# A change to a kernel

A Trainium2 kernel in raw Bass. Each change is traced through the code before it is run; then its result is given, and at the end why.

## The inputs

From the reference program:

~~~python
kernel_name = 'mk_decoder_postln_d2_seqx_r4_9d2732'
~~~

The reference program's inputs, by name, type and shape:

~~~text
x: float32 [4, 512, 256]
ctx_512: float32 [4, 1601, 128]
L0_attn_in_proj_weight: float32 [768, 256]
L0_attn_in_proj_bias: float32 [768]
L0_attn_out_proj_weight: float32 [256, 256]
L0_attn_out_proj_bias: float32 [256]
L0_xattn_Wq: float32 [256, 256]
L0_xattn_bq: float32 [256]
L0_xattn_Wk: float32 [128, 256]
L0_xattn_bk: float32 [256]
L0_xattn_Wv: float32 [128, 256]
L0_xattn_bv: float32 [256]
L0_ffn_w_router: float32 [16, 256]
L0_ffn_gate_up_proj: float32 [16, 256, 1024]
L0_ffn_down_proj: float32 [16, 512, 256]
L0_ffn_w_gate: float32 [512, 256]
L0_ffn_w_up: float32 [512, 256]
L0_ffn_w_down: float32 [256, 512]
L1_attn_wq_w: float32 [256, 256]
L1_attn_wq_b: float32 [256]
L1_attn_wk_w: float32 [256, 256]
L1_attn_wk_b: float32 [256]
L1_attn_wv_w: float32 [256, 256]
L1_attn_wv_b: float32 [256]
L1_attn_wo_w: float32 [256, 256]
L1_attn_wo_b: float32 [256]
L1_xattn_Wq: float32 [256, 256]
L1_xattn_bq: float32 [256]
L1_xattn_Wk: float32 [128, 256]
L1_xattn_bk: float32 [256]
L1_xattn_Wv: float32 [128, 256]
L1_xattn_bv: float32 [256]
L1_xattn_Wo: float32 [256, 256]
L1_xattn_bo: float32 [256]
L1_ffn_Wq: float32 [256, 256]
L1_ffn_routers: float32 [255, 256]
L1_ffn_leaf_keys: float32 [256, 256]
L1_ffn_leaf_values: float32 [256, 256]
L1_ffn_Wout_w: float32 [256, 256]
L1_ffn_Wout_b: float32 [256]
~~~

## The kernel

This version passes the check below. Parts that the changes do not touch are left out, as marked.

~~~python
from contextlib import ExitStack
import numpy as np
import concourse.bass as bass
from concourse import mybir
F32 = mybir.dt.float32
BF16 = mybir.dt.bfloat16
I32 = mybir.dt.int32
ALU = mybir.AluOpType
ACT = mybir.ActivationFunctionType
AX = mybir.AxisListType.X
P = 128
B, L, D = 4, 512, 256
# ... lines 13 to 15 left out
KD = D // P
# ... lines 17 to 21 left out
BANK = 512
# ... lines 23 to 46 left out
class Tail:
    def __init__(self, env, c, name, banks, tiles, kc, behind=0, inputs=True, copied=False, slots=None, scaled=False):
        self.env, self.tiles, self.kc, self.banks, self.behind = env, tiles, kc, banks, behind
# ... lines 50 to 53 left out
        sb, sem = env.alloc(c)
# ... lines 55 to 79 left out
    def free(self, engine, sem, c, ring=None):
# ... lines 81 to 83 left out
    def pool_residual(self, pool, c, add):
        x = self.env.x
        for t in self.tiles(c):
            last = pool.tensor_tensor(x[:, t, :], x[:, t, :], add(t), ALU.add)
# ... lines 88 to 124 left out
    def dve_add(self, dve, c):
# ... lines 126 to 128 left out
        dve.tensor_tensor(r, r, self.x_chunk(c), ALU.add).then_inc(self.s_r, 1)
    def dve_sum(self, dve, c, biased=True):
# ... lines 131 to 134 left out
        dve.tensor_tensor(self.r[:, c % self.ring, :, :], self.ps(1, c).rearrange("p (t n) -> p t n", t=self.tc),
                          self.x_chunk(c), ALU.add).then_inc(self.s_r, 1)
    def dve_stats(self, dve, c, ready=None):
# ... lines 138 to 146 left out
        dve.tensor_scalar(self.ve[:, u, :], self.mv[:, u, :, 1], EPS, None, ALU.add).then_inc(self.s_ve, 1)
# ... lines 148 to 151 left out
    def dve_apply(self, dve, c):
        u = c % self.ring
        dve.wait_ge(self.s_rstd, c + 1)
        for i, t in enumerate(self.tiles(c)):
# ... lines 156 to 163 left out
    def act_apply(self, act, c):
        u = c % self.ring
        act.wait_ge(self.s_nm, c + 1)
        for i, t in enumerate(self.tiles(c)):
# ... lines 168 to 173 left out
    def pe_out(self, pe, c):
        pe.wait_ge(self.s_xn, c + 1)
        self.free(pe, self.s_xT, c, self.slots[2])
        for i, t in enumerate(self.tiles(c)):
# ... lines 178 to 188 left out
class LastChunk:
    HALVES = 2
    def __init__(self, env, tail, sem, c):
        self.env, self.tail, self.c = env, tail, c
# ... lines 193 to 207 left out
    def of(self, h):
# ... lines 209 to 246 left out
    def dve_stats(self, dve, h):
        tail, u = self.tail, self.of(h)
        dve.wait_ge(self.s_proj, h + 1)
        dve.wait_ge(tail.s_xb, self.c + 1)
        dve.tensor_tensor(tail.r[:, 0, u, :], self.proj(h).rearrange("p (t n) -> p t n", t=self.n), self.x(h),
                          ALU.add).then_inc(self.s_r, 1)
# ... lines 253 to 260 left out
        dve.tensor_scalar(tail.ve[:, 0, u], tail.mv[:, 0, u, 1], EPS, None, ALU.add).then_inc(self.s_ve, 1)
    def pool_rstd(self, pool, h):
        tail, u = self.tail, self.of(h)
        pool.wait_ge(self.s_ve, h + 1)
        pool.tensor_tensor(tail.rstd[:, 0, u], tail.ve[:, 0, u], self.env.mhalf[:, 0:self.n], ALU.pow).then_inc(self.s_rstd, 1)
    def dve_apply(self, dve, h):
        tail = self.tail
        dve.wait_ge(self.s_rstd, h + 1)
        for i, t in enumerate(self.ts[h]):
# ... lines 270 to 273 left out
    def pe_out(self, pe, h):
        pe.wait_ge(self.s_xn, h + 1)
        for i, t in enumerate(self.ts[h]):
# ... lines 277 to 283 left out
def slot_runs(slots):
    runs = []
    for i, j in enumerate(slots):
# ... lines 287 to 293 left out
class Split:
    def __init__(self, env, c, name, width, bias, dst, slots, ring, rope=None, width_of=None, homes=None):
        self.env, self.width, self.bias, self.dst, self.rope, self.ring = env, width, bias, dst, rope, ring
# ... lines 297 to 300 left out
        sb, sem = env.alloc(c)
# ... lines 302 to 333 left out
    def dve_rot(self, dve, n, full, ps_a, ps_b):
# ... lines 335 to 339 left out
        dve.scalar_tensor_tensor(self.ta[:, u, :], ps_a, ba, self.rope(n)[0], ALU.add, ALU.mult)
        dve.scalar_tensor_tensor(self.tb[:, u, :], ps_b, bb, self.rope(n)[1], ALU.add, ALU.mult).then_inc(self.s_rot, 1)
    def dve_rest(self, dve, n, ps=None):
# ... lines 343 to 349 left out
        else:
            dve.scalar_tensor_tensor(self.rest[:, u, 0:self.width_of(n)], ps, self.bias(n), self.part(n, 0),
                                     ALU.add, ALU.subtract).then_inc(self.s_rest, 1)
    def pool_whole(self, pool, n):
# ... lines 354 to 357 left out
        pool.tensor_tensor(self.whole[:, u, :], self.ta[:, n % 2, :], self.tb[:, n % 2, :], ALU.add).then_inc(self.s_whole, 1)
# ... lines 359 to 362 left out
    def sp_out(self, sp, n):
        sp.wait_ge(self.s_lo, n + 1)
        for dst, parts in zip(self.dst(n), self.slots(n)):
            for s0, slots, j, same in slot_runs(parts):
                src = self.parts[:, n % self.ring, j:j + (1 if same else slots), 0:self.width_of(n)]
                if same:
                    src = src.to_broadcast([P, slots, self.width_of(n)])
# ... lines 370 to 378 left out
        self.env = env
        sb, sem = env.alloc(c)
# ... lines 381 to 408 left out
        self.env = env
        sb, sem = env.alloc(c)
# ... lines 411 to 454 left out
class Values:
    def __init__(self, env, c, name, items, dst):
        self.env, self.items, self.dst = env, items, dst
        sb, sem = env.alloc(c)
# ... lines 459 to 466 left out
        for n, (b, kts, rows) in enumerate(items):
# ... lines 468 to 484 left out
    def sp_out(self, sp, n):
        b, kts, rows = self.items[n]
        sp.wait_ge(self.s_v, n + 1)
        for i, kt in enumerate(kts):
# ... lines 489 to 493 left out
def l0_attn(nc, env):
    w, PS = env.w, env.PS
# ... lines 496 to 504 left out
    with ExitStack() as c_:
        sb, sem = env.alloc(c_)
# ... lines 507 to 554 left out
        LOADS_C = 16 * (len(env.loads["c"]) + 1)
        ZR = 8
        with nc.Block() as block:
            @block.sync
            def _(sp):
# ... lines 560 to 575 left out
                sp.wait_ge(s_wc, 16 * (len(env.loads["c"]) + 1))
                sp.wait_ge(s_zd, 16 * -(-ETILES // ZR))
            @block.tensor
            def _(pe):
# ... lines 580 to 603 left out
                def pair(p):
# ... lines 605 to 619 left out
                    for j, kt in enumerate(kts):
# ... lines 621 to 628 left out
                pe.wait_ge(s_wa, 16 * (len(env.loads["a"]) - 2))
# ... lines 630 to 698 left out
            def _(act):
                for n, (dst, src) in enumerate(env.loads["a"]):
                    act.dma_start(dst, src).then_inc(s_wa if n >= 2 else s_w0, 16)
                for dst, src in env.loads["c"]:
# ... lines 703 to 712 left out
                def pair(p):
                    if p == 0:
                        act.wait_ge(s_wa, 16 * (len(env.loads["a"]) - 2))
# ... lines 716 to 757 left out
            def _(pool):
# ... lines 759 to 763 left out
                for i in range(0, ETILES, ZR):
                    n = min(ZR, ETILES - i)
                    pool.dma_start(env.xg[i * P:(i + n) * P, :].rearrange("(a p) n -> p a n", p=P),
                                   zt[:, :].unsqueeze(1).to_broadcast([P, n, D])).then_inc(s_zd, 16)
                pool.wait_ge(s_wa, 16 * (len(env.loads["a"]) - 2))
# ... lines 769 to 773 left out
                pool.tensor_copy(bkb[:, :, :], w["c0_bk"].unsqueeze(2).to_broadcast([P, KD, P])).then_inc(s_bkb, 1)
# ... lines 775 to 777 left out
            def _(dve):
# ... lines 779 to 783 left out
                def attend(c):
                    v5 = qkv[:, c % 2, :, :].rearrange("p s (h n) -> p s h n", n=3 * HD)
                    dve.wait_ge(s_qkv, B * (c + 1))
                    for s in range(B):
                        pr = prod[:, s % 2, :, :].rearrange("p t (h d) -> p t h d", d=HD)
                        link(dve.tensor_tensor(pr, v5[:, s, :, 0:HD].unsqueeze(1).to_broadcast([P, B, H, HD]),
                                               v5[:, :, :, HD:2 * HD], ALU.mult))
                        last = dve.tensor_reduce(sc[:, s, :, :].rearrange("p t h -> p (t h)"),
                                                 prod[:, s % 2, :, :].rearrange("p t (h d) -> p (t h) d", d=HD), AX, ALU.add)
                    link(last)
                    link(dve.tensor_reduce(mx[:, :, :], sc[:, :, :, :].rearrange("p s t h -> p s h t"), AX, ALU.max))
                    dve.tensor_tensor(sc[:, :, :, :], sc[:, :, :, :],
                                      mx[:, :, :].unsqueeze(2).to_broadcast([P, B, B, H]),
# ... lines 797 to 801 left out
                    link(dve.tensor_reduce(sm[:, :, :], ex[:, :, :, :].rearrange("p s t h -> p s h t"), AX, ALU.add))
                    link(dve.reciprocal(rs[:, :, :], sm[:, :, :]))
                    link(dve.tensor_tensor(ex[:, :, :, :], ex[:, :, :, :],
                                           rs[:, :, :].unsqueeze(2).to_broadcast([P, B, B, H]), ALU.mult))
                    if c >= 2:
                        dve.wait_ge(tail.s_cT_ps, c - 1)
                    for s in range(B):
                        pr = prod[:, s % 2, :, :].rearrange("p t (h d) -> p t h d", d=HD)
                        m = dve.tensor_tensor(pr, ex[:, s, :, :].unsqueeze(3).to_broadcast([P, B, H, HD]),
# ... lines 811 to 816 left out
                        link(dve.tensor_tensor(half[:, :, :], prod[:, s % 2, 0:2, :], prod[:, s % 2, 2:4, :], ALU.add))
                        last = dve.tensor_tensor(cx[:, c % 2, s, :], half[:, 0, :], half[:, 1, :], ALU.add)
# ... lines 819 to 828 left out
                link(dve.scalar_tensor_tensor(brow[:, 0, :], bpart[:, 1, :], env.ident[0:3, 1:2], brow[:, 0, :], ALU.mult, ALU.add))
                dve.scalar_tensor_tensor(bparts[:, :], brow[:, 1, :], env.ident[0:3, 2:3], brow[:, 0, :],
                                         ALU.mult, ALU.add).then_inc(s_bp, 1)
                for c in range(TB):
                    attend(c)
                def key_bias(n, t):
                    if n % 8 == 0:
                        dve.wait_ge(s_cx0, n)
                    dve.tensor_tensor_reduce(byc[:, n % 8, :], env.x[:, t, :], env.crow[:, 0:D], 1.0, 0.0,
                                             ALU.mult, ALU.add, cx0[:, t:t + 1]).then_inc(s_cx0, 1)
# ... lines 839 to 854 left out
                for n, t in enumerate(tiles(TB - 1)):
                    key_bias(len(early) + n, t)
                dve.wait_ge(s_cx0, T)
                dve.tensor_scalar(env.cq[:, :], cx0[:, :], env.crow[:, D:D + 1], None, ALU.add)
def l0_xattn(nc, env):
    w, PS = env.w, env.PS
# ... lines 861 to 864 left out
    env.logits = M_PS[:, P:P + T * E]
    with ExitStack() as c_:
        sb, sem = env.alloc(c_)
# ... lines 868 to 908 left out
        env.s_fw = sem("f_w")
        ROUNDS = ((0, 8), (8, CT))
        SPLIT = BANK // P
        bank = lambda n: PS[:, n * BANK:(n + 1) * BANK]
        with nc.Block() as block:
            @block.sync
            def _(sp):
# ... lines 916 to 922 left out
                for dst, src in env.loads["f"]:
# ... lines 924 to 930 left out
            def _(pe):
# ... lines 932 to 962 left out
                def values(t):
# ... lines 964 to 972 left out
                    for n, (k0, k1) in enumerate(ROUNDS):
# ... lines 974 to 1054 left out
            def _(pool):
                for t in range(T):
                    last = pool.tensor_tensor(env.x[:, t, :], env.x[:, t, :], w["c0_bv"], ALU.add)
# ... lines 1058 to 1064 left out
            def _(dve):
# ... lines 1066 to 1071 left out
                    dve.wait_ge(s_pps, 2 * t + 1)
                    if t >= 2:
                        dve.wait_ge(s_zps, t - 1)
                    dve.tensor_copy(pT[:, t % 2, SPLIT:2 * SPLIT, :].rearrange("p k n -> p (k n)"),
                                    P_PS[:, BANK:2 * BANK]).then_inc(s_pTd, 1)
                def shift(t):
                    dve.wait_ge(s_sps, t + 1)
                    dve.tensor_reduce(mxs[:, t:t + 1], S_PS[:, 0:CTX], AX, ALU.max).then_inc(s_mx, 1)
                    dve.wait_ge(s_mx, t + 1)
                    link(dve.tensor_tensor(top[:, t:t + 1], mxs[:, t:t + 1], cq[:, t:t + 1], ALU.add))
                    dve.tensor_tensor(nb[:, t:t + 1], cq[:, t:t + 1], top[:, t:t + 1], ALU.subtract).then_inc(s_nb, 1)
                def norm(t):
                    dve.wait_ge(s_pr, t + 1)
                    link(dve.reciprocal(rinv[:, t:t + 1], rsum[:, t:t + 1]))
                    if t == 0:
                        dve.wait_ge(s_xb, 1)
                    dve.wait_ge(s_ops, t + 1)
                    dve.scalar_tensor_tensor(r[:, t % 2, :], O_PS[:, 0:D], rinv[:, t:t + 1], env.x[:, t, :],
                                             ALU.mult, ALU.add).then_inc(s_r, 1)
                    dve.wait_ge(s_r, t + 1)
                    link(dve.bn_stats(st[:, :], r[:, t % 2, :]))
                    link(dve.bn_aggr(mv[:, :], st[:, :]))
                    dve.tensor_scalar(ve[:, :], mv[:, 1:2], EPS, None, ALU.add).then_inc(s_ve, 1)
                    dve.wait_ge(s_rstd, t + 1)
                    dve.tensor_scalar(env.x[:, t, :], r[:, t % 2, :], mv[:, 0:1], rstd[:, 0:1],
                                      ALU.subtract, ALU.mult).then_inc(s_xn, 1)
                for t in range(T + 2):
                    if 1 <= t <= T:
                        turned(t - 1)
                    for n in pieces_at(t - 1):
                        kp.dve_rest(dve, n)
                    if t < T:
                        shift(t)
                    if t >= 2:
                        norm(t - 2)
def l0_ffn(nc, env, hb):
    w, PS = env.w, env.PS
    R = 3
    with ExitStack() as c_:
        sb, sem = env.alloc(c_)
        iota, thr, iota32 = env.iota16, env.thr16, env.iota32
        hT = sb("hT", [P, FC, N], F32)
        slot = sb("slot", [P, T], I32)
        xs = sb("xs", [P, T, D], F32)
        s_l1 = sem("f_l1")
        s_dve = sem("f_dve")
        s_top = sem("f_top")
        s_ex = sem("f_exp")
        s_cnt = sem("f_cnt")
        s_rank = sem("f_rank")
        s_slot = sem("f_slot")
        s_tab = sem("f_tab")
        s_xs = sem("f_xs")
        s_scat = sem("f_scat", keep=True)
# ... lines 1126 to 1133 stand in the diff
        after_tile = {4 + 4 * n: ROUTE_ITEMS + n for n in range(len(items) - ROUTE_ITEMS)}
        assert max(after_tile) < LAST
        def shared_bank(n):
            return 4 if n >= ROUTE_ITEMS or n % 2 == 0 else 2
        def shared_pe(pe, n, halves=range(2)):
            c, f = items[n]
            if n == 0:
                pe.wait_ge(env.s_fw, 16 * len(env.loads["f"]))
            if n >= ROUTE_ITEMS:
                pe.wait_ge(s_sh, n)
            elif n >= 2:
                pe.wait_ge(s_sh, n - 1)
            for e in halves:
                name = ("f_wg", "f_wu")[e]
                o = PS[:, (shared_bank(n) + e) * BANK:(shared_bank(n) + e + 1) * BANK]
                for k in range(KD):
                    last = pe.matmul(o, w[name][:, k, f * P:(f + 1) * P], env.xT[:, k, c * L:(c + 1) * L],
                                     start=(k == 0), stop=(k == KD - 1))
            if e == 1:
                last.then_inc(s_sps, 1)
        def shared_dve(dve, n):
            c, f = items[n]
            dve.wait_ge(s_sg, n + 1)
            dve.tensor_tensor(hT[:, f, c * L:(c + 1) * L], silu[:, n % 2, :],
                              PS[:, (shared_bank(n) + 1) * BANK:(shared_bank(n) + 2) * BANK],
                              ALU.mult).then_inc(s_sh, 1)
        def shared_act(act, n):
            act.wait_ge(s_sps, n + 1)
            if n >= 2:
                act.wait_ge(s_sh, n - 1)
            act.activation(silu[:, n % 2, :], PS[:, shared_bank(n) * BANK:(shared_bank(n) + 1) * BANK],
                           ACT.Silu).then_inc(s_sg, 1)
        with ExitStack() as c2:
            sb2, sem2 = env.alloc(c2)
            lg = sb2("lg", [P, T, E], F32)
            top = sb2("top1", [P, T], F32)
            lt = sb2("lt", [P, T, E], F32)
            idx = sb2("idx", [P, T], F32)
            oh = sb2("oh", [P, T, E], F32)
            en = sb2("en", [P, T], F32)
            e1 = sb2("e1", [P, T], F32)
            sg = sb2("sgm", [P, T], F32)
            pre = sb2("pre", [P, T + 1, E], F32)
            nt3 = sb2("nt3", [P, E, E], F32)
            cs = sb2("cs", [P, 2, 2 * E], F32)
            nt = sb2("nt", [P, E], F32)
            st = sb2("st1", [P, E], F32)
            sbase = sb2("sbase", [P, E], F32)
            sf = sb2("sf", [P, T], F32)
            le = sb2("le", [1, ETILES, E], F32)
            tf = sb2("tf", [1, ETILES], F32)
            tf2 = sb2("tf2", [1, ETILES], F32)
            wgu = sb2("wgu", [P, R, KD, 2 * F], F32)
            wdn = sb2("wdn", [P, R, FC, D], F32)
# ... lines 1188 to 1205 left out
            with nc.Block() as block:
                @block.sync
                def _(sp):
# ... lines 1209 to 1223 left out
                    for dst, src in env.loads["1"]:
                        sp.dma_start(dst, src).then_inc(s_l1, 16)
# ... lines 1226 to 1235 left out
                    for j in range(1, ETILES - R):
                        reload(j, j % R)
                    sp.wait_ge(s_yps, ETILES - R)
                    load_down(LAST, LAST % R)
                    sp.wait_ge(s_l1, 16 * len(env.loads["1"]))
                @block.tensor
                def _(pe):
                    def turn(j, u):
                        pe.wait_ge(s_ldx[u], 16 * (j // R + 1))
                        if j >= 1:
                            pe.wait_ge(s_t, j)
                        for k in range(KD):
                            last = pe.transpose(T_PS[:, k * P:(k + 1) * P], xt[:, u, k * P:(k + 1) * P], env.ident)
                        last.then_inc(s_tps, 1)
                    def gate_up(j, u):
                        pe.wait_ge(s_ldw[u], 16 * (j // R + 1))
                        pe.wait_ge(s_t, j + 1)
                        if j == 1:
                            pe.wait_ge(s_sh, ROUTE_ITEMS)
                        for f in range(2 * FC):
                            for k in range(KD):
                                last = pe.matmul(GU(j)[:, f * P:(f + 1) * P], wgu[:, u, k, f * P:(f + 1) * P],
                                                 xtT[:, u, k, :], start=(k == 0), stop=(k == KD - 1))
                        last.then_inc(s_gu, 1)
                    def down(j, u):
                        pe.wait_ge(s_ldd[u], 16 * (j // R + 1))
                        pe.wait_ge(s_h, j + 1)
                        if j >= 1:
                            pe.wait_ge(s_y, j)
                        for f in range(FC):
                            last = pe.matmul(Y_PS[:, 0:D], ht[:, u, f, :], wdn[:, u, f, :],
                                             start=(f == 0), stop=(f == FC - 1))
                        last.then_inc(s_yps, 1)
                    shared_pe(pe, 0)
                    shared_pe(pe, 1, (0,))
                    pe.wait_ge(s_cnt, 1)
                    pe.matmul(PS[:, BANK:BANK + E], env.tri, pre[:, T, :], start=True, stop=True)
                    pe.matmul(PS[:, BANK + E:BANK + 2 * E], env.ones, pre[:, T, :], start=True,
                              stop=True).then_inc(s_rank, 1)
                    shared_pe(pe, 1, (1,))
                    for n in range(2, ROUTE_ITEMS):
                        shared_pe(pe, n)
                    turn(0, 0)
                    gate_up(0, 0)
                    turn(1, 1)
                    for j in range(1, ETILES):
                        gate_up(j, j % R)
                        if j < LAST:
                            turn(j + 1, (j + 1) % R)
                        down(j - 1, (j - 1) % R)
                        if j in after_tile:
                            shared_pe(pe, after_tile[j])
                    down(LAST, LAST % R)
                    pe.wait_ge(s_sh, len(items))
                    for t in range(2 * DONE):
# ... lines 1291 to 1296 stand in the diff
                        act.wait_ge(s_tps, j + 1)
                        if j >= R:
                            act.wait_ge(s_gu, j - R + 1)
                        act.activation(xtT[:, u, :, :].rearrange("p k n -> p (k n)"), T_PS[:, 0:D], ACT.Copy).then_inc(s_t, 1)
                    def gate(j):
                        act.wait_ge(s_gu, j + 1)
                        if j >= 2:
                            act.wait_ge(s_h, j - 1)
                        act.activation(sgt[:, j % 2, :], GU(j)[:, 0:F], ACT.Silu).then_inc(s_g, 1)
                    act.wait_ge(s_top, 1)
                    act.activation(en[:, :], top[:, :], ACT.Exp, scale=-1.0).then_inc(s_ex, 1)
                    for n in range(ROUTE_ITEMS):
                        shared_act(act, n)
                    turn(0, 0)
                    gate(0)
                    turn(1, 1)
                    for j in range(1, ETILES):
                        gate(j)
                        if j < LAST:
                            turn(j + 1, (j + 1) % R)
                        if j in after_tile:
                            shared_act(act, after_tile[j])
                @block.gpsimd
                def _(pool):
                    def out(j, u):
                        pool.wait_ge(s_y, j + 1)
                        pool.dma_start(env.yg_t[j], yt[:, u, :]).then_inc(s_yo[u], 16)
                    for u in range(hb.RING):
                        hb.ones(pool, u)
                    pool.wait_ge(s_slot, 1)
                    for t in range(T):
                        pool.wait_ge(s_xs, t + 1)
                        pool.indirect_dma_start(out=env.xg, out_offset=bass.IndirectOffsetOnAxis(ap=slot[:, t:t + 1], axis=0),
                                                in_=xs[:, t, :], in_offset=None).then_inc(s_scat, 16)
                    for j in range(ETILES):
                        out(j, j % R)
                    for u in range(R):
                        pool.wait_ge(s_yo[u], 16 * ((ETILES - u + R - 1) // R))
                @block.vector
                def _(dve):
                    steps = [0]
                    def link(ins):
                        steps[0] += 1
                        ins.then_inc(s_dve, 1)
                        dve.wait_ge(s_dve, steps[0])
                    te = lambda a: a.unsqueeze(2).to_broadcast([P, T, E])
                    ie = iota.unsqueeze(1).to_broadcast([P, T, E])
                    link(dve.tensor_copy(lg[:, :, :].rearrange("p t e -> p (t e)"), env.logits))
                    dve.tensor_reduce(top[:, :], lg[:, :, :], AX, ALU.max).then_inc(s_top, 1)
                    dve.wait_ge(s_top, 1)
                    link(dve.tensor_tensor(lt[:, :, :], lg[:, :, :], te(top[:, :]), ALU.is_lt))
                    link(dve.scalar_tensor_tensor(lg[:, :, :], lt[:, :, :], float(E), ie, ALU.mult, ALU.add))
                    link(dve.tensor_reduce(idx[:, :], lg[:, :, :], AX, ALU.min))
                    dve.memset(pre[:, 0, :], 0.0)
                    link(dve.tensor_tensor(oh[:, :, :], ie, te(idx[:, :]), ALU.is_equal))
                    for t in range(T):
                        ins = dve.tensor_tensor(pre[:, t + 1, :], pre[:, t, :], oh[:, t, :], ALU.add)
                        if t < T - 1:
                            link(ins)
                    ins.then_inc(s_cnt, 1)
                    link(dve.memset(cs[:, :, :], 0.0))
                    dve.wait_ge(s_ex, 1)
                    link(dve.tensor_scalar(e1[:, :], en[:, :], 1.0, None, ALU.add))
                    link(dve.reciprocal(sg[:, :], e1[:, :]))
                    shared_dve(dve, 0)
                    dve.wait_ge(s_rank, 1)
                    link(dve.tensor_tensor(nt3[:, :, :], PS[:, BANK + E:BANK + 2 * E].unsqueeze(2).to_broadcast([P, E, E]),
                                           thr.unsqueeze(1).to_broadcast([P, E, E]), ALU.is_gt))
                    link(dve.tensor_reduce(nt[:, :], nt3[:, :, :], AX, ALU.add))
                    link(dve.tensor_copy(cs[:, 0, E:2 * E], nt[:, :]))
                    for n in range(4):
                        a, b, d = n % 2, (n + 1) % 2, 1 << n
                        link(dve.tensor_tensor(cs[:, b, E:2 * E], cs[:, a, E:2 * E], cs[:, a, E - d:2 * E - d], ALU.add))
                    end = cs[:, 0, E:2 * E]
                    link(dve.tensor_tensor(le[:, :, :], end[0:1, :].unsqueeze(1).to_broadcast([1, ETILES, E]),
                                           iota32[0:1, :].unsqueeze(2).to_broadcast([1, ETILES, E]), ALU.is_le))
                    link(dve.tensor_reduce(tf[:, :], le[:, :, :], AX, ALU.add))
                    link(dve.tensor_scalar(tf2[:, :], tf[:, :], float(E - 1), None, ALU.min))
                    dve.tensor_copy(table[:, :], tf2[:, :]).then_inc(s_tab, 1)
                    shared_dve(dve, 1)
                    link(dve.tensor_tensor(st[:, :], end, nt[:, :], ALU.subtract))
                    link(dve.scalar_tensor_tensor(sbase[:, :], st[:, :], float(P), PS[:, BANK:BANK + E], ALU.mult, ALU.add))
                    link(dve.tensor_tensor(lt[:, :, :], pre[:, 0:T, :], sbase[:, :].unsqueeze(1).to_broadcast([P, T, E]), ALU.add))
                    link(dve.tensor_tensor(lg[:, :, :], lt[:, :, :], oh[:, :, :], ALU.mult))
                    link(dve.tensor_reduce(sf[:, :], lg[:, :, :], AX, ALU.add))
                    dve.tensor_copy(slot[:, :], sf[:, :]).then_inc(s_slot, 1)
                    for n in range(2, ROUTE_ITEMS):
                        for t in range((n - 2) * TB, min((n - 1) * TB, T)):
                            dve.tensor_scalar(xs[:, t, :], env.x[:, t, :], sg[:, t:t + 1], None, ALU.mult).then_inc(s_xs, 1)
                        shared_dve(dve, n)
                    def hidden(j, u):
                        dve.wait_ge(s_g, j + 1)
                        if j >= R:
                            dve.wait_ge(s_yps, j - R + 1)
                        dve.tensor_tensor(ht[:, u, :, :].rearrange("p f n -> p (f n)"), sgt[:, j % 2, :],
                                          GU(j)[:, F:2 * F], ALU.mult).then_inc(s_h, 1)
                    def out(j, u):
                        dve.wait_ge(s_yps, j + 1)
                        if j >= R:
                            dve.wait_ge(s_yo[u], 16 * (j // R))
                        dve.tensor_copy(yt[:, u, :], Y_PS[:, 0:D]).then_inc(s_y, 1)
                    hidden(0, 0)
                    for j in range(1, ETILES):
                        hidden(j, j % R)
                        out(j - 1, (j - 1) % R)
# ... lines 1402 to 1407 stand in the diff
    w, PS = env.w, env.PS
    LAG, AHEAD = 4, 3
    LOADS = (6, 8, 10)
    LATE = 12
    blocks = [(b, name, m) for b in range(B) for name in ("q", "k") for m in range(KD)]
    REST = range(len(blocks) - KD, len(blocks))
    STEPS = LAG + len(blocks) // KD + 1
    blocks_at = lambda c: range((c - LAG) * KD, (c - LAG + 1) * KD) if 0 <= (c - LAG) * KD < len(blocks) else ()
    with ExitStack() as c_:
        _, sem = env.alloc(c_)
        tail = Tail(env, c_, "t2", (0, 0, 2), PAIR_TILES, FC, inputs=False)
        hb.semaphores(sem, "sa")
        s_all = sem("f_all")
        s_ga = [sem(f"f_ga{c}", keep=True) for c in range(CHUNKS)]
        def bias(n):
            b, name, m = blocks[n]
            return w["s_b" + name][:, m:m + 1], w["s_b" + name][:, 1 - m:2 - m]
        def dst(n):
            b, name, m = blocks[n]
            rows = (env.qs if name == "q" else env.ks).rearrange("(b s m p) l -> b m p s l", b=B, m=KD, p=P)
            return [rows[b][m]]
        val = Values(env, c_, "sv", [(b, tuple(range(TB)), P) for b in range(B)], env.vs)
        sp_ = Split(env, c_, "sqk", L, bias, dst, lambda n: [SLOTS[blocks[n][1]]], 4, homes=lambda n: HOMES[blocks[n][1]],
                    rope=lambda n: (env.cos, env.sin_neg if blocks[n][2] == 0 else env.sin))
        first = FirstMaxima(env, hb, sem)
        units_at = lambda c: range((c - CHUNKS - 2) * first.STEP, (c - CHUNKS - 1) * first.STEP) if c in (CHUNKS + 2, CHUNKS + 3) else ()
        pair = lambda item: PS[:, (4 + 2 * (item % 2)) * BANK:(6 + 2 * (item % 2)) * BANK]
        item_of = lambda n: 3 * (n // 4) + n % 4 // KD
        def item_free(pe, item):
            b, what = divmod(item - 2, 3)
            if b >= 0:
                pe.wait_ge(val.s_v, b + 1) if what == 2 else sp_.freed(pe, 4 * b + KD * what + 1)
        def store(sp, n):
            if n % 4 == 3 and n // 4 < B - 1:
                val.sp_out(sp, n // 4)
            sp_.sp_out(sp, n)
        with nc.Block() as block:
            @block.gpsimd
            def _(pool):
                def gather(c):
                    for t in PAIR_TILES(c):
                        pool.indirect_dma_start(out=xs[:, t, :], out_offset=None, in_=env.yg,
                                                in_offset=bass.IndirectOffsetOnAxis(ap=slot[:, t:t + 1], axis=0)
                                                ).then_inc(s_ga[c], 16)
                for c in range(AHEAD):
                    gather(c)
                for c in range(STEPS):
                    if c < CHUNKS:
                        tail.pool_rstd(pool, c)
                    if c + AHEAD < CHUNKS:
                        gather(c + AHEAD)
                    for n in blocks_at(c):
                        sp_.pool_whole(pool, n)
                    for n in blocks_at(c - 1):
# ... lines 1462 to 1509 left out
            def _(dve):
                val.init(dve)
                for c in range(STEPS):
                    if c < CHUNKS:
# ... lines 1514 to 1517 left out
                        dve.tensor_tensor(tail.r[:, u, :, :], tail.r[:, u, :, :], xs[:, 2 * c:2 * c + 2, :],
                                          ALU.add).then_inc(s_all, 1)
# ... lines 1520 to 1553 left out
class HeadBuffers:
    RING = 3
    def __init__(self, env, c, name, NK, causal, qp, kp, vp, Q=None):
# ... lines 1557 to 1559 left out
        sb, _ = env.alloc(c)
# ... lines 1561 to 1564 left out
        sb, sem = env.alloc(c)
# ... lines 1566 to 1588 left out
    def load_k(self, sp, g, u):
        for half in range(2):
            for odd in range(2):
# ... lines 1592 to 1595 left out
                else:
                    for j, part in enumerate(K_PARTS[half]):
# ... lines 1598 to 1601 left out
        self.env, self.tail, self.split = env, tail, split
# ... lines 1603 to 1605 left out
        env, (b, m) = self.env, divmod(n, KD)
# ... lines 1607 to 1629 left out
class FirstMaxima:
# ... lines 1631 to 1633 left out
        self.env, self.hb = env, hb
# ... lines 1635 to 1648 left out
    def dve_unit(self, dve, n):
# ... lines 1650 to 1652 left out
        dve.tensor_tensor_reduce(src[:, 0:width], src[:, 0:width], self.env.later[:, L - width:L], 1.0, -3e38,
                                 ALU.add, ALU.max, self.hb.mx[:, 0, col + qt:col + qt + 1]).then_inc(self.s_1free, 1)
def heads_loop(nc, env, name, hb, OT, keys=None, queries=None):
    PS = env.PS
# ... lines 1657 to 1676 left out
    rest_after = {(1, BEHIND + 1 + 2 * i): n for i, n in enumerate(keys.rest)} if causal else {}
    LATER = range(2 * KD, B * KD)
    project_at = {3 + 2 * (KD * i + k): (n, k) for i, n in enumerate(LATER) for k in range(KD)}
    split_after = {10 + 4 * i: n for i, n in enumerate(LATER)}
# ... lines 1681 to 1694 left out
    with ExitStack() as c:
        sb, sem = env.alloc(c)
# ... lines 1697 to 1723 left out
        bank = lambda place: PS[:, (4 + place % R1) * BANK:(5 + place % R1) * BANK]
        M_PS = lambda g: bank(shift_at(g))[0:2 * COLS, 0:P]
        O_PS = PS[:, 7 * BANK:8 * BANK]
        with nc.Block() as block:
# ... lines 1728 to 1768 left out
            def _(pool):
# ... lines 1770 to 1798 left out
                if not causal:
                    parts(0)
                    for t in range(T):
                        last = pool.tensor_tensor(env.x[:, t, :], env.x[:, t, :], env.w["x_bo"], ALU.add)
# ... lines 1803 to 1962 left out
            def _(dve):
                def unit(g, n):
# ... lines 1965 to 1971 left out
                    elif causal:
                        k1 = (qt + 1) * P
                        dve.tensor_tensor_reduce(src[:, 0:k1], src[:, 0:k1], env.later[:, L - k1:L], 1.0, -3e38,
                                                 ALU.add, ALU.max, mx[:, g % 2, col + qt:col + qt + 1]).then_inc(s_1free, 1)
                    else:
                        dve.tensor_reduce(part[:, g % 2, col + qt, e:e + 1], src[:, 0:cut[e + 1] - cut[e]], AX, ALU.max).then_inc(s_1free, 1)
                def of_cuts(g):
                    dve.wait_ge(s_1free, reduced(at(g, U - 1)))
                    if g >= 2:
                        dve.wait_ge(s_mh, g - 1)
                    dve.tensor_reduce(mx[:, g % 2, :], part[:, g % 2, :, :], AX, ALU.max, negate=True).then_inc(s_cuts, 1)
                def high(g):
                    dve.wait_ge(s_1free, reduced(at(g, U - 1)))
                    dve.tensor_scalar(mh[:, :, 0, :], by(g), -1.0, None, ALU.mult).then_inc(s_step, 1)
                def low(g):
                    dve.wait_ge(s_step, g + 1)
                    dve.scalar_tensor_tensor(mh[:, :, 1, :], by(g), -1.0, mh[:, :, 0, :], ALU.mult, ALU.subtract).then_inc(s_mh, 1)
                def shift(g):
                    dve.wait_ge(s_1, shift_at(g) + 1)
                    dve.tensor_copy(mrow[:, :], M_PS(g)).then_inc(s_1free, 1)
                for g in range(GROUPS):
                    for n in range(U):
                        if g or not causal:
                            unit(g, n)
                        if causal and (g, n) in rest_after:
                            keys.split.dve_rest(dve, rest_after[g, n])
                        if not causal and not g and n in split_after:
                            queries.split.dve_rest(dve, split_after[n], queries.ps(split_after[n]))
                        if g and n == 0 and not causal:
                            of_cuts(g - 1)
                        if causal and g and n == BEHIND - 3:
                            high(g - 1)
                        if causal and g and n == BEHIND - 2:
                            low(g - 1)
                        if causal and g and n == BEHIND:
                            shift(g - 1)
                if causal:
                    high(GROUPS - 1)
                    low(GROUPS - 1)
                    shift(GROUPS - 1)
                else:
                    of_cuts(GROUPS - 1)
def heads_tail(nc, env, name, OT, here, later_, hb=None):
    w, PS = env.w, env.PS
    queries = hb is not None
    wo, bo = w[here + "_wo"], w[here + "_bo"]
    STEPS = CHUNKS + 3
    blocks_at = lambda c: range((c - 5) // 2 * KD, (c - 3) // 2 * KD) if queries and c in (5, 7) else ()
    with ExitStack() as c_:
        sb, sem = env.alloc(c_)
        tail = Tail(env, c_, name, (2, 4, 2), PAIR_TILES, KD, behind=3)
        if queries:
            sp_ = Split(env, c_, "xq", L, lambda n: w["x_bq"][:, n % KD:n % KD + 1],
                        lambda n: [a.rearrange("(n p s) l -> n p s l", p=P, s=PROD)[n] for a in env.qx], lambda n: Q_PARTS, 4)
            later = LaterQueries(env, tail, sp_)
            hb.semaphores(sem, "xa")
            s_wd = sem("l1_wd")
            s_ones = sem("l1_ones")
# ... lines 2030 to 2040 stand in the diff
        with nc.Block() as block:
            @block.tensor
            def _(pe):
                def by_query(t):
                    b, i = divmod(t, TB)
                    if t >= 2:
                        pe.wait_ge(s_cx, t - 1)
                    for g in range(G):
                        last = pe.transpose(PS[:, (t % 2) * BANK + g * P:(t % 2) * BANK + (g + 1) * P],
                                            OT[:, b * G + g, i * P:(i + 1) * P], env.ident)
                    last.then_inc(s_ops, 1)
# ... lines 2052 to 2065 stand in the diff
                            by_query(t)
                    for n in blocks_at(c):
                        query_block(n)
                    if 3 <= c < CHUNKS + 3:
                        pe.wait_ge(tail.s_cT, min(c, CHUNKS))
                        tail.pe_out(pe, c - 3)
                    if 1 <= c <= CHUNKS:
                        tail.pe_proj(pe, c - 1, lambda k: wo[:, k, :])
                    if c < CHUNKS:
                        tail.pe_in(pe, c, lambda i: cx[:, (2 * c + i) % 4, :], lambda i: pe.wait_ge(s_cx, 2 * c + i + 1))
            @block.scalar
            def _(act):
                for c in range(STEPS):
                    for n in blocks_at(c):
                        sp_.act_hi(act, n, Q_PS(n))
                    if 3 <= c < CHUNKS + 3:
                        tail.act_out(act, c - 3)
                    if c < CHUNKS:
                        tail.act_in(act, c)
                    for n in blocks_at(c):
# ... lines 2086 to 2092 stand in the diff
                    if queries and c < 2 * hb.RING:
                        pool.wait_ge(tail.s_xb, c + 1)
                        hb.ones_tile(pool, c // 2, c % 2).then_inc(s_ones, 1)
                        pool.wait_ge(s_ones, c + 1)
                    if 1 <= c <= CHUNKS:
                        tail.pool_rstd(pool, c - 1)
                    for n in blocks_at(c):
                        sp_.pool_lo(pool, n)
            @block.vector
            def _(dve):
                def context(t):
                    if t >= 4:
                        dve.wait_ge(tail.s_cT_ps, t // 2 - 1)
                    o = PS[:, (t % 2) * BANK:(t % 2 + 1) * BANK].rearrange("p (h n) -> p h n", n=VW)
                    dve.wait_ge(s_ops, t + 1)
                    dve.reciprocal(rc[:, t % 2, :], o[:, :, HD:HD + 1].rearrange("p h n -> p (h n)")).then_inc(s_rc, 1)
# ... lines 2109 to 2119 stand in the diff
                            context(t)
                    if 2 <= c < CHUNKS + 2:
                        tail.dve_apply(dve, c - 2)
                    if 1 <= c <= CHUNKS:
                        tail.dve_sum(dve, c - 1)
                        tail.dve_stats(dve, c - 1)
                    for n in blocks_at(c):
                        sp_.dve_rest(dve, n, Q_PS(n))
            if queries:
                @block.sync
                def _(sp):
                    def keys(g):
                        sp.wait_ge(s_ones, 2 * g + 2)
                        hb.load_k(sp, g, g)
                    keys(0)
                    for dst, src in env.loads["d"]:
                        sp.dma_start(dst, src).then_inc(s_wd, 16)
                    keys(1)
                    for n in range(KD):
                        sp_.sp_out(sp, n)
                    sp_.sp_end(sp, KD)
                    hb.load_q(sp, 0, 0)
                    for n in range(KD, 2 * KD):
                        sp_.sp_out(sp, n)
                    sp.wait_ge(s_wd, 16 * len(env.loads["d"]))
    return later if queries else None
def l1_out(nc, env, OT, wo):
    w, PS = env.w, env.PS
    M = D
    NG = M - 1
    DEPTH = 8
    OUT, GATES, LEAVES, TREE, LAST = 2, 3, 4, 5, 6
    STEPS = CHUNKS + LAST + 1
    with ExitStack() as c_:
        sb, sem = env.alloc(c_)
        proj = Tail(env, c_, "t4", (2, 4, 2), PAIR_TILES, KD, behind=3, slots=(2, 1, 2), scaled=True)
        tree = Tail(env, c_, "t5", (6, 7, 5), PAIR_TILES, KD, slots=(1, 1, 1), scaled=True)
        rc = sb("t4_rc", [P, 2, H], F32)
        cx = sb("t4_cx", [P, 4, D], F32)
        wr = sb("wr", [P, KD, M], F32)
        lw = sb("lw", [P, KD, D], F32)
        og = sb("og", [P, 2, 2, M, 2], F32)
        lp = sb("lp", [P, 2, 2, M // 2], F32)
        leaf = sb("leaf", [P, 2, 2, M], F32)
        s_ops = sem("t4_ops")
        s_rc = sem("t4_rc")
        s_cx = sem("t4_cx")
        s_wps = sem("d_wps")
        s_w = sem("d_w")
        s_lw = sem("d_lw")
        s_gps = sem("d_gps")
        s_og = sem("d_og")
        s_dve = sem("d_dve")
        s_leaf = sem("d_leaf")
# ... lines 2174 to 2177 left out
        with nc.Block() as block:
            @block.tensor
            def _(pe):
# ... lines 2181 to 2187 left out
                def gates(c):
# ... lines 2189 to 2193 left out
                    for i, t in enumerate(PAIR_TILES(c)):
# ... lines 2195 to 2200 left out
                for s in range(STEPS):
# ... lines 2202 to 2214 left out
                    if s == 1:
                        for n, (a, b_, width) in enumerate((("d_wq", "d_rT", NG), ("d_lvT", "d_woT", D))):
# ... lines 2217 to 2229 left out
            def _(act):
                def gates(c):
# ... lines 2232 to 2235 left out
                    for e, sign in enumerate((-1.0, 1.0)):
# ... lines 2237 to 2263 left out
            def _(dve):
# ... lines 2265 to 2269 left out
                def context(t):
# ... lines 2271 to 2276 left out
                    dve.tensor_tensor(cx[:, t % 4, :].rearrange("p (h d) -> p h d", d=HD), o[:, :, 0:HD],
                                      rc[:, t % 2, :].unsqueeze(2).to_broadcast([P, H, HD]), ALU.mult).then_inc(s_cx, 1)
                def leaves(c):
# ... lines 2280 to 2283 left out
                    for level in range(1, DEPTH):
                        n = 1 << level
                        dst = leaf[:, c % 2, :, :] if level == DEPTH - 1 else lp[:, level % 2, :, 0:2 * n]
                        last = dve.tensor_tensor(dst.rearrange("p t (n e) -> p t n e", e=2),
                                                 above.unsqueeze(3).to_broadcast([P, 2, n, 2]),
# ... lines 2289 to 2295 left out
                for s in range(STEPS):
# ... lines 2297 to 2302 left out
                    if s == 1:
                        dve.wait_ge(s_wps, 2)
                        dve.tensor_tensor(lw[:, :, :], PS[:, 6 * BANK:7 * BANK].rearrange("p (k n) -> p k n", k=KD),
                                          w["d_bout"].unsqueeze(1).to_broadcast([P, KD, D]), ALU.add).then_inc(s_lw, 1)
# ... lines 2307 to 2335 left out
def build(nc, d):
    env = Env()
    env.d = d
    with ExitStack() as ctx:
        layer_sems = []
        def alloc(c):
            def sb(name, shape, dt):
                return c.enter_context(nc.sbuf_tensor(name, shape, dt))
            def sem(name, keep=False):
                handle = nc.alloc_semaphore(name)
                if not keep:
                    layer_sems.append(handle)
                return handle
            return sb, sem
        def next_layer():
            with nc.Block() as block:
                @block.sync
                def _(sp):
                    numbers = sorted(handle.num for handle in layer_sems)
                    first = numbers[0]
                    for n, number in enumerate(numbers):
# ... lines 2357 to 2362 left out
        env.alloc, env.next_layer = alloc, next_layer
        sb, sem = alloc(ctx)
        scratch = lambda name, shape, dt: nc.dram_tensor(name, shape, dt, kind="Internal").ap()
        env.kw = scratch("kw", (B * D, CTX), F32)
        env.kx = scratch("kx", (B * D, 3, CTX), BF16)
        env.qx = scratch("qx", (2, B * H * HALF, L), BF16)
        env.vx = scratch("vx", (GROUPS, CTX, G * VW), F32)
        env.ks = scratch("ks", (B * D * len(SLOTS["k"]), L), BF16)
        env.qs = scratch("qs", (B * D * len(SLOTS["q"]), L), BF16)
        env.vs = scratch("vs", (GROUPS, L, G * VW), F32)
        env.xg = scratch("xg", (ETILES * P, D), F32)
        env.yg = scratch("yg", (ETILES * P, D), F32)
        env.xg_t = env.xg.rearrange("(j p) n -> j p n", p=P)
        env.yg_t = env.yg.rearrange("(j p) n -> j p n", p=P)
        env.gu_t, env.dn_t = d["f_gu"], d["f_dn"]
        psum = ctx.enter_context(nc.psum_tensor("psum", [P, 8 * BANK], F32))
        env.PS = psum[:, :]
        env.x = sb("x_sb", [P, T, D], F32)
        env.xT = sb("xT_sb", [P, KD, N], F32)
        env.cf = sb("cf_sb", [P, CF], F32)
        env.cb = sb("cb_sb", [P, P], BF16)
        mh = sb("mhalf", [P, TB], F32)
        env.mhalf = mh[:, :]
# ... lines 2386 to 2390 left out
        env.ident, env.tri, env.ones, env.iota16, env.thr16, env.iota32, env.cos, env.sin, env.sin_neg, env.later = parts
        env.identb = env.cb[:, :]
        env.w, env.loads = {}, {"a": [], "c": [], "f": [], "1": [], "d": []}
        def weights(layer, c, region=None):
            sbw, _ = alloc(c)
            used = 0
            for name, (k, n, l) in MATS.items():
                if l == layer:
                    if k == P:
                        t = sbw(name + "_sb", [P, n], F32)
                        env.w[name] = t[:, :]
                        env.loads[layer].append((t[:, :], d[name]))
                    else:
# ... lines 2404 to 2409 left out
                        env.loads[layer].append((t[:, :, :], d[name].rearrange("(k p) n -> p k n", p=P)))
            if layer == "a":
                t = sbw("a0_bin_sb", [3, 3 * D], F32)
                env.w["a0_bin"] = t[:, :]
                env.loads[layer].insert(1, (t[:, :], d["a0_bin"].partition_broadcast(3)))
            for name, l in ROWS.items():
                if l == layer:
                    t = sbw(name + "_sb", [P, D], F32)
                    env.w[name] = t[:, :]
                    env.loads[layer].append((t[:, :], d[name].partition_broadcast(P)))
            for name, l in COLS.items():
                if l == layer:
                    t = sbw(name + "_sb", [P, KD], F32)
                    env.w[name] = t[:, :]
                    env.loads[layer].append((t[:, :], d[name]))
# ... lines 2425 to 2468 left out
    put(np.eye(P, dtype=np.float32))
# ... lines 2470 to 2516 left out
~~~

## The check

Each version is built for the chip and then run in the instruction-level simulator with its race detector on. The run must end, and the outputs must be finite and agree with the reference within bounds. A version can fail by a data race, a semaphore race, a deadlock, NaN or inf, wrong values, a read of memory that it has not written, or a refusal by the build. The simulator fills memory that was never written with NaN and refuses most reads of bytes that still belong to an earlier tile. The race detector takes semaphore waits and drains, with what follows from them, as order. Queue order serves between TensorE's matmuls and transposes, except in the row-tile case below; on another engine it does not order a compute instruction's write after an earlier compute instruction's read, whatever the distance. It also counts as data races, when nothing orders them, two engines on one PSUM bank and 32-partition quadrant, reads included; two matmuls from different row tiles of one tiling mode into one bank and quadrant; and two Pool instructions in which different Q7 cores both read or both write the same 16 partitions, the cores being counted from each operand's start partition. A wait on an engine's compute instruction covers its earlier compute instructions. Most reads of SBUF or PSUM bytes last written under another tensor's name are refused, padding included.

## Change 1, to the kernel above

~~~diff
--- before.py
+++ after.py
@@ -1126,8 +1126,12 @@
         s_sps = sem("f_sps")
         s_sg = sem("f_sg")
         s_sh = sem("f_sh")
+        s_bvb = sem("f_bvb")
+        s_bps = sem("f_bias_ps")
         table = sb("table", [1, ETILES], I32)
         silu = sb("silu", [P, 2, L], F32)
+        bvb = lambda n: silu[:, n, 0:KD * P].rearrange("p (k n) -> p k n", k=KD)
+        B_PS = lambda n: PS[:, (6, 2)[n] * BANK:(6, 2)[n] * BANK + D]
         items = [(c, f) for c in range(B) for f in range(FC)]
         ROUTE_ITEMS = 10
         LAST = ETILES - 1
@@ -1291,6 +1295,12 @@
                         for k in range(FC):
                             pe.matmul(PS[:, t * D:(t + 1) * D], hT[:, k, t * P:(t + 1) * P], w["f_wd"][:, k, :],
                                       start=(k == 0), stop=(k == FC - 1))
+                    pe.wait_ge(s_l1, 16 * len(env.loads["1"]))
+                    for n, of in enumerate("sx"):
+                        pe.wait_ge(s_bvb, n + 1)
+                        for k in range(KD):
+                            last = pe.matmul(B_PS(n), bvb(n)[:, k, :], w[of + "_wo"][:, k, :], start=(k == 0), stop=(k == KD - 1))
+                        last.then_inc(s_bps, 1)
                 @block.scalar
                 def _(act):
                     def turn(j, u):
@@ -1402,6 +1412,12 @@
                         if j in after_tile:
                             shared_dve(dve, after_tile[j])
                     out(LAST, LAST % R)
+                    dve.wait_ge(s_l1, 16 * len(env.loads["1"]))
+                    for n, of in enumerate("sx"):
+                        dve.tensor_copy(bvb(n), w[of + "_bv"].unsqueeze(2).to_broadcast([P, KD, P])).then_inc(s_bvb, 1)
+                    for n, of in enumerate("sx"):
+                        dve.wait_ge(s_bps, n + 1)
+                        dve.tensor_tensor(w[of + "_bo"], B_PS(n), w[of + "_bo"], ALU.add)
         env.next_layer()
         return combine_and_prepare(nc, env, hT, xs, slot, hb)
 def combine_and_prepare(nc, env, hT, xs, slot, hb):
@@ -2030,11 +2046,6 @@
         Q_PS = lambda n: PS[:, (6 + n % 2) * BANK:(7 + n % 2) * BANK]
         rc = sb(name + "_rc", [P, 2, H], F32)
         cx = sb(name + "_cx", [P, 4, D], F32)
-        bvb = sb(name + "_bvb", [P, 2, KD, P], F32)
-        s_bvb = sem(name + "_bvb")
-        s_bps = sem(name + "_bps")
-        s_bias = sem(name + "_bias")
-        B_PS = lambda n: PS[:, 7 * BANK + n * D:7 * BANK + (n + 1) * D]
         s_ops = sem(name + "_ops")
         s_rc = sem(name + "_rc")
         s_cx = sem(name + "_cx")
@@ -2052,14 +2063,7 @@
                 def query_block(n):
                     if n >= 2:
                         sp_.freed(pe, n - 2)
-                    else:
-                        pe.wait_ge(s_bias, 2)
                     later.project(pe, n, Q_PS(n))
-                for n, of in enumerate((here, later_)):
-                    pe.wait_ge(s_bvb, n + 1)
-                    for k in range(KD):
-                        last = pe.matmul(B_PS(n), bvb[:, n, k, :], w[of + "_wo"][:, k, :], start=(k == 0), stop=(k == KD - 1))
-                    last.then_inc(s_bps, 1)
                 for c in range(STEPS):
                     if c < CHUNKS:
                         for t in PAIR_TILES(c):
@@ -2086,7 +2090,6 @@
                         sp_.act_mid(act, n)
             @block.gpsimd
             def _(pool):
-                pool.wait_ge(s_bias, 1)
                 for c in range(STEPS):
                     if c < CHUNKS:
                         tail.pool_residual(pool, c, lambda t: bo)
@@ -2109,11 +2112,6 @@
                     dve.wait_ge(s_rc, t + 1)
                     dve.tensor_tensor(cx[:, t % 4, :].rearrange("p (h d) -> p h d", d=HD), o[:, :, 0:HD],
                                       rc[:, t % 2, :].unsqueeze(2).to_broadcast([P, H, HD]), ALU.mult).then_inc(s_cx, 1)
-                for n, of in enumerate((here, later_)):
-                    dve.tensor_copy(bvb[:, n, :, :], w[of + "_bv"].unsqueeze(2).to_broadcast([P, KD, P])).then_inc(s_bvb, 1)
-                dve.wait_ge(s_bps, 2)
-                for n, of in enumerate((here, later_)):
-                    dve.tensor_tensor(w[of + "_bo"], B_PS(n), w[of + "_bo"], ALU.add).then_inc(s_bias, 1)
                 for c in range(STEPS):
                     if c < CHUNKS:
                         for t in PAIR_TILES(c):
~~~

### Trace

1. The diff, hunk by hunk.
- `l0_ffn` head: semaphores `s_bvb`, `s_bps`; `bvb(n)` is a view of `silu[:, n, 0:256]`; `B_PS(0)` is bank 6, `B_PS(1)` is bank 2, 256 columns each.
- `l0_ffn` PE tail: wait on `s_l1`, then per n a wait on `s_bvb`, two matmuls and an increment of `s_bps`.
- `l0_ffn` DVE tail: wait on `s_l1`, two broadcast copies into `silu`, then two adds into `w["s_bo"]` and `w["x_bo"]`.
- `heads_tail` declarations: `bvb`, three semaphores and the bank 7 view removed.
- `heads_tail` PE: `wait_ge(s_bias, 2)` for blocks 0 and 1 and the bias matmuls removed.
- `heads_tail` Pool: `wait_ge(s_bias, 1)` removed.
- `heads_tail` DVE: copies and adds removed.

2. Shapes. `silu` is `[P, 2, 512]` F32, KD = 256/128 = 2, so `silu[:, n, 0:256]` splits into `[P, 2, 128]`. `w[of + "_bv"]` is used as `[P, KD]`, broadcast to `[P, 2, 128]`. The matmul takes `bvb(n)[:, k, :]` as a 128x128 stationary operand and `wo[:, k, :]` as 128x256 moving, giving 256 fp32 columns, half a bank. All are fp32 in SBUF with PSUM output. The add has one PSUM and one SBUF input, and the Trainium skill's PSUM page allows VectorE at most one tensor input from PSUM. Every operand is legal.

3. Does the DVE overwrite `silu` while an earlier read is open? `shared_dve` reads `silu[:, n % 2, :]` on the same DVE, and queue order does not order a write after a read there. The last such call comes from `after_tile`, and `assert max(after_tile) < LAST` puts it before `hidden(LAST)`. `hidden(LAST)` raises `s_h` to LAST + 1. PE `down(LAST)` waits `s_h >= LAST + 1` and raises `s_yps` to LAST + 1. DVE `out(LAST)` waits `s_yps >= LAST + 1`. The chain DVE, PE, DVE covers every `shared_dve` read before the first copy. The ACT writes of `silu` were waited for through `s_sg` in each `shared_dve`. Both halves of `silu` are free.

4. Who writes the bytes PE reads? Copy 0 raises `s_bvb` to 1, copy 1 to 2; PE waits 1, then 2. One engine increments and the thresholds are exact. The tensor name stays `silu`, and columns 0 to 255 of each half are fully written. Nothing else reads `silu` afterwards in the printed lines.

5. Weights. Sync issues each item of `env.loads["1"]` with 16 on `s_l1`, and its own closing wait uses the same total, so `16 * len(env.loads["1"])` is the full count, the only value that the Trainium skill's DMA page treats as all data landed. Are `s_wo`, `x_wo`, `s_bv`, `x_bv`, `s_bo`, `x_bo` in group "1"? Their table is left out. The old `heads_tail` read them at block start while it only issued group "d" there, with `s_wd` waited last by Sync. They therefore landed before that block, and "1" is the group loaded for that layer. If one belonged to an earlier group, it had landed sooner still.

6. Bank 6. The `T_PS` and `Y_PS` definitions are left out. A transposed tile's last reader is ACT `turn(LAST)`, and PE waited `s_t >= LAST + 1` in `gate_up(LAST)`. The last reader of `Y_PS` is DVE `out(LAST)`, which precedes copy 0 on DVE, so `s_bvb >= 1` covers it. Whichever of them holds bank 6, its reads are over.

7. Bank 2. Earlier users are odd shared items below `ROUTE_ITEMS` (banks 2 and 3) and probably `GU` of odd j. `wait_ge(s_sh, len(items))` covers all shared reads, including ACT's through `s_sg`. `s_h >= LAST + 1` covers DVE reads of every `GU`, and through `s_g` those of ACT. No reader remains.

8. Does bank 2 overwrite results kept for the combine? The loop `for t in range(2 * DONE)` writes `PS[:, t * D:(t + 1) * D]`, two tiles per bank, so banks 0 to DONE - 1. The value of DONE is left out. `combine_and_prepare` builds its tail on banks `(0, 0, 2)` with pairs at banks 4 to 7. The third entry, base 2, is a separate use, so a kept projection starting at base 0 has banks 0 and 1 before it reaches base 2. That fits DONE of at most 2, leaving bank 2 unused by kept sums. The printed lines show no kept result in bank 2.

9. Bank conflicts among the new accesses. DVE reads bank 6 after `s_bps >= 1`, while PE may be writing bank 2: different banks. DVE reads bank 2 only after `s_bps >= 2`, whose increment is on the second group's last matmul. Each group starts with `start=True` in its own bank, so neither clears the other's written-bits.

10. Deadlock? PE reaches the new code after `down(LAST)` has already released `out(LAST)`. DVE does both copies with no wait on PE between them, then waits `s_bps`. Sync issues group "1" before its reload loop and waits on nothing new. No cycle exists.

11. The adds carry no increment. Their next reader is `pool_residual` in `heads_tail`, which adds `bo`, and later `heads_loop` with `x_bo`. Several blocks and `env.next_layer()` lie between; the block's close also has to publish unsignalled results such as `env.cq` from the last DVE instruction of `l0_attn`, read in the next block. The combine's printed lines use `s_bq` and `s_bk` through `"s_b" + name` with q or k only, never a bo. The sum is applied once, because the old add is removed.

12. Removed waits in `heads_tail`. `s_bias >= 1` on Pool protected `bo`, now finished in an earlier block. `s_bias >= 2` on PE protected bank 7, where `Q_PS(1)` lives; the bias matmuls and reads of bank 7 went with it. By its place before the step loop it ordered only the DVE prologue, so it never covered the transposed x that `later.project` reads. The semaphores of `Tail` carry the rest.

13. Names and counts. `f_bvb` and `f_bias_ps` differ from every printed semaphore name. Two are added and three removed; neither uses `keep`, so both join `layer_sems` and are cleared after the block. SBUF only shrinks, by 2 KiB per partition in `heads_tail`.

14. Weighing. The riskiest new access is the DVE copy over `silu`, closed by the chain `s_h`, `down(LAST)`, `s_yps`, `out(LAST)`. The remaining doubt is the unseen value of DONE and the group of the moved weights; the evidence favours both. The forecast is that the version passes.

Verdict before the run: it passes the check (chance of passing: 87 in 100).

### Result

The version passed the check. It also gave the right result on a Trainium2 chip.

## Why change 1 passed

A near version failed with a data race:

~~~text
PsumBankConflict: PSUM bank conflict (core 0): DVE READ(psum) and the earlier PE WRITE(psum) both use PSUM bank 6, partitions 0-31, and nothing orders them: the earlier instruction is PE instruction #1614 and engine DVE is only synchronized with PE instructions through #1612.
Prior Instruction I-4730 :  PE Matmult out=[dt.float32@psum_set+3328:[[4096, 128], [1, 256]]] in=[dt.float32@x_wo_sb_set+256:[[512, 128], [1, 256]], dt.float32@silu_set+640:[[1024, 128], [1, 128]]] start_tensor_calc=False stop_tensor_calc=True tile_size=(128, 128) tile_position=(0, 0)  update:S[f_bias_ps]++1
[cut]
~~~

From that version to this one:

~~~diff
--- before.py
+++ after.py
@@ -1132,5 +1132,5 @@
         silu = sb("silu", [P, 2, L], F32)
         bvb = lambda n: silu[:, n, 0:KD * P].rearrange("p (k n) -> p k n", k=KD)
-        B_PS = lambda n: PS[:, 6 * BANK + n * D:6 * BANK + (n + 1) * D]
+        B_PS = lambda n: PS[:, (6, 2)[n] * BANK:(6, 2)[n] * BANK + D]
         items = [(c, f) for c in range(B) for f in range(FC)]
         ROUTE_ITEMS = 10
~~~

The easiest place to break is the overlap between the two bias groups. DVE adds `B_PS(0)` after `dve.wait_ge(s_bps, 1)`, while PE may already be running the second group's matmuls, which wait only for `s_bvb >= 2`, and DVE raises that before either add. Nothing orders the first add against the second group.

`B_PS = lambda n: PS[:, (6, 2)[n] * BANK:(6, 2)[n] * BANK + D]` keeps this legal: the read is in bank 6 and the concurrent write in bank 2.

The near version put both groups in bank 6, at `6 * BANK + n * D`. Its message shows that fault. The PE write is at offset 3328 = 6·512 + 256, so n = 1, with `x_wo` as operand, and it is the matmul that updates `f_bias_ps`. DVE is synchronized only through PE #1612, while the write is #1614, two later. The DVE instruction's text is cut; likely it is the n = 0 add. The columns are disjoint, so the bank alone makes the conflict. The rule stands in the message and in the Trainium skill's PSUM page, which has a TensorE write beside a VectorE read in one bank and quadrant raising `PSUM_COLLISION`.

The copies into `silu` hold through `s_h`, `down(LAST)`, `s_yps` and `out(LAST)`, the last DVE call before them.

The trace in hindsight. The forecast was right. Step 9 decided it: it set the read of bank 6 beside the write of bank 2 and found different banks, the point on which the near version failed.

Step 10 holds: the printed lines put the loads of group "1" before the reload loop, and the diff touches no Sync line, so Sync waits on nothing new. Step 12 misplaces the removed PE wait: `pe.wait_ge(s_bias, 2)` stood in `query_block`, which is called inside the step loop, and the DVE increments of `s_bias` stood before the loop. Its conclusion holds, because those increments came after nothing but the DVE prologue.

Steps 5, 6, 7 and 8 rested on left-out lines: the group of the moved weights, the banks of `T_PS`, `Y_PS` and `GU`, and `DONE`. The passing run settles these for the simulator, and the correct chip result agrees. Step 11's reading of `env.cq` was an inference.

To carry over. When one engine reads the result of one matmul group while TensorE may already write the next, check that the two groups lie in different PSUM banks (or quadrants); disjoint columns of one bank are not enough.
